# A change to a kernel

A Trainium2 kernel in Tile for eight cores. Each change is traced through the code before it is run; then its result is given, and at the end why.

## The inputs

From the reference program:

~~~python
kernel_name = 'mk_xattn_ffn_d1_seqx_r8_f20e63'
~~~

The reference program's inputs, by name, type and shape, before any split over the cores:

~~~text
x: bfloat16 [16, 128, 256]
fside_S2_0: bfloat16 [128]
ctx_2048: bfloat16 [16, 128, 256]
L0_xattn_k: bfloat16 [16, 256]
L0_ffn_w_gate: bfloat16 [256, 8]
L0_ffn_w1: bfloat16 [8, 256, 512]
L0_ffn_w3: bfloat16 [8, 256, 512]
L0_ffn_w2: bfloat16 [8, 512, 256]
~~~

## The kernel

This version passes the check below.

~~~python
import numpy as np
import ml_dtypes
from concourse import mybir
import concourse.bass as bass
from concourse.libnrt import PhysicalAddress, logical_to_physical_core_id
from concourse.kernels.custom_comms.operand import get_peer_info
F32 = mybir.dt.float32
BF = mybir.dt.bfloat16
ALU = mybir.AluOpType
AF = mybir.ActivationFunctionType
CORES = ("core_a", "core_b", "hbm")
EPS = 1e-5
C = 64
LIMIT_BITS = 0x42800000
def input_shard_spec():
    return {
        "x": (None, CORES, None),
        "ctx_2048": (None, CORES, None),
        "fside_S2_0": (CORES,),
        "L0_xattn_k": (CORES, None),
    }
def phys_of(arm, q):
    lg = arm.logical - arm.logical % 8 + q
    return PhysicalAddress.from_phys(logical_to_physical_core_id(lg, arm.node_id_4), node_id=arm.node_id_4)
def const_table():
    t = np.zeros((128, 128 * 4 + 64 + 8), np.float32)
    p = np.arange(128)[:, None]
    m = np.arange(128)[None, :]
    t[:, 0:128] = p == m
    t[:, 128:256] = p + m == 127
    t[:, 256:384] = (p % 16) == (m % 16)
    t[:, 384:512] = p <= m
    t[:, 512:576] = np.arange(1, 65)[None, :]
    t[:, 576:584] = -2e-7 * np.arange(8)[None, :]
    return t.astype(ml_dtypes.bfloat16)
def kernel(tc, ins, outs):
    nc = tc.nc
    x, ctx, kk, bias = ins["x"], ins["ctx_2048"], ins["L0_xattn_k"], ins["fside_S2_0"]
    wg, w1, w3, w2 = ins["L0_ffn_w_gate"], ins["L0_ffn_w1"], ins["L0_ffn_w3"], ins["L0_ffn_w2"]
    out = outs[0]
    V = nc.vector
    ctab = nc.inline_tensor(const_table())
    zero = nc.inline_tensor(np.zeros((2, 128), ml_dtypes.bfloat16))
    with (
        tc.sbuf_pool(name="const", bufs=1) as cp,
        tc.sbuf_pool(name="work", bufs=2) as wp,
        tc.tile_pool(name="dr", bufs=1, space=bass.MemoryType.DRAM) as dp,
        tc.psum_pool(name="pbig", bufs=4) as pbig,
        tc.psum_pool(name="pt", bufs=2) as pt,
        tc.psum_pool(name="pacc", bufs=1) as pacc,
    ):
        pad = dp.tile([2, 384], BF, name="pad")
        ct = cp.tile([128, 584], BF, name="ct")
        sk = cp.tile([128, 2], BF, name="sk")
        wgs = cp.tile([128, 2, 8], BF, name="wgs")
        xs = [cp.tile([128, 256], BF, name="xs%d" % h) for h in range(2)]
        cs = [cp.tile([128, 256], BF, name="cs%d" % h) for h in range(2)]
        def rows(t, h):
            return t[:, h * 8:(h + 1) * 8, :].rearrange("b i l -> i b l")
        nc.scalar.dma_start(out=pad[:, 128:384], in_=kk[:, :])
        nc.sync.dma_start(out=xs[0][:], in_=rows(x, 0))
        nc.gpsimd.dma_start(out=pad[:, 0:128], in_=zero[:, :])
        nc.sync.dma_start(out=cs[0][:], in_=rows(ctx, 0))
        nc.gpsimd.dma_start(out=ct[:, 0:256], in_=ctab[:, 0:256])
        nc.sync.dma_start(out=xs[1][:], in_=rows(x, 1))
        nc.sync.dma_start(out=cs[1][:], in_=rows(ctx, 1))
        w1s = [cp.tile([128, 2, 2, 512], BF, name="w1s%d" % q) for q in range(4)]
        for h in range(2):
            nc.gpsimd.dma_start(out=sk[:, h:h + 1], in_=bias[h * 8:h * 8 + 8].unsqueeze(1).unsqueeze(2).to_broadcast([8, 16, 1]))
        nc.gpsimd.dma_start(out=ct[:, 256:584], in_=ctab[:, 256:584])
        nc.gpsimd.dma_start(out=wgs[:], in_=wg[:, :].rearrange("(k p) e -> p k e", p=128))
        nc.scalar.preload_act_table_set("natural_log_exp_and_others")
        warm = cp.tile([128, 512], BF, name="warm")
        V.memset(warm[:].bitcast(mybir.dt.uint32), 0)
        epsb = cp.tile([128, 1], F32, name="epsb")
        V.memset(epsb[:], EPS)
        ones = cp.tile([128, 128], BF, name="ones")
        V.memset(ones[:], 1.0 / 256)
        rcv = [cp.tile([128, 8, 256], BF, name="rcv%d" % h) for h in range(2)]
        V.memset(rcv[0][:].bitcast(mybir.dt.uint32), 0)
        V.memset(rcv[1][:, 0:4, :].bitcast(mybir.dt.uint32), 0)
        nc.scalar.copy(rcv[1][:, 4:8, :].rearrange("p c l -> p (c l)").bitcast(F32).rearrange("p (a n) -> p a n", a=2), warm[:].bitcast(F32).unsqueeze(1).to_broadcast([128, 2, 256]))
        with tc.collective(replica_groups=[list(range(8))], shared_outs=[rcv[0][:], rcv[1][:]], sems=2) as cc, tc.manual_schedule():
            body(tc, nc, cp, wp, dp, pbig, pt, pacc, rcv, cc, ctab, pad, ct, sk, wgs, xs, cs, warm, epsb, ones,
                 w1s, w1, w3, w2, out)
def body(tc, nc, cp, wp, dp, pbig, pt, pacc, rcv, cc, ctab, pad, ct, sk, wgs, xs, cs, warm, epsb, ones, w1s, w1, w3, w2, out):
    V, S, T, G, D = nc.vector, nc.scalar, nc.tensor, nc.gpsimd, nc.sync
    gt = [cp.tile([128, 256], BF, name="gt%d" % h) for h in range(2)]
    gn = [cp.tile([128, 256], BF, name="gn%d" % h) for h in range(2)]
    w3s = [cp.tile([128, 2, 2, 512], BF, name="w3s%d" % q) for q in range(4)]
    w2s = [cp.tile([128, 2, 4, 256], BF, name="w2s%d" % q) for q in range(4)]
    def load_w(q):
        D.dma_start(out=w1s[q][:], in_=w1[2 * q:2 * q + 2].rearrange("e (k p) i -> p e k i", p=128))
        D.dma_start(out=w3s[q][:], in_=w3[2 * q:2 * q + 2].rearrange("e (k p) i -> p e k i", p=128))
        D.dma_start(out=w2s[q][:], in_=w2[2 * q:2 * q + 2].rearrange("e (k p) i -> p e k i", p=128))
    for h in range(2):
        p0 = pad[:]
        D.dma_start(out=gt[h][:], in_=bass.AP(p0.tensor, p0.offset + h * 384 + 1, [[1, 128], [1, 256]]))
    for q in range(4):
        load_w(q)
    ident = ct[:, 0:128]
    flipm = ct[:, 128:256]
    bmask = ct[:, 256:384]
    tri = ct[:, 384:512]
    iota1 = ct[:, 512:576]
    tie = ct[:, 576:584]
    skf = cp.tile([128, 2], F32, name="skf")
    mh = [cp.tile([128, 128], BF, name="mh%d" % h) for h in range(2)]
    acc = [pacc.tile([128, 512], F32, name="acc%d" % h) for h in range(2)]
    res = [cp.tile([128, 256], F32, name="res%d" % h) for h in range(2)]
    xn = [cp.tile([128, 256], BF, name="xn%d" % h) for h in range(2)]
    P = [[cp.tile([128, 2, C], BF, name="P%d%d" % (h, q)) for q in range(4)] for h in range(2)]
    PTs = [cp.tile([128, 4, 128], BF, name="PTs%d" % h) for h in range(2)]
    wgh = cp.tile([128, 2, 2, 8], BF, name="wgh")
    z = [dict(), dict()]
    def warmup(n, w=512):
        wt = pbig.tile([128, 512], F32, name="wt", tag="big")
        for i in range(n):
            T.matmul(wt[:, 0:w], warm[:, 0:128], warm[:, 0:w], start=True, stop=True)
    def ln_stats(h):
        st = wp.tile([128, 6], F32, name="st")
        mv = wp.tile([128, 2], F32, name="mv")
        rs = wp.tile([128, 1], F32, name="rs")
        V.bn_stats(st[:], xs[h][:])
        z[h].update(st=st, mv=mv, rs=rs)
    def ln_rs(h):
        st, mv, rs = z[h]["st"], z[h]["mv"], z[h]["rs"]
        V.bn_aggr(mv[:], st[:])
        S.activation(rs[:], mv[:, 1:2], AF.Ln, bias=epsb[:])
        S.activation(rs[:], rs[:], AF.Exp, scale=-0.5)
    def ln_apply(h, E=V):
        v = cp.tile([128, 256], BF, name="v%d" % h)
        E.tensor_scalar(out=v[:], in0=xs[h][:], scalar1=z[h]["mv"][:, 0:1], scalar2=z[h]["rs"][:, 0:1], op0=ALU.subtract, op1=ALU.mult)
        z[h]["v"] = v
    def trans(h, src, name, evac):
        tp = pt.tile([128, 2, 128], BF, name="tp", tag="t")
        for s in range(2):
            T.transpose(tp[:, s, :], src[:, s * 128:(s + 1) * 128], ident)
        o = cp.tile([128, 2, 128], BF, name="%s%d" % (name, h))
        evac(o[:], tp[:])
        z[h][name] = o
    def toeplitz(h, evac):
        gp = pt.tile([128, 256], F32, name="gp", tag="t")
        T.matmul(gp[:], flipm, gt[h][:], start=True, stop=True)
        evac(gn[h][:], gp[:])
    def gate_mean():
        gm = acc[1][:, 256:264]
        for s in range(2):
            T.matmul(gm, ones[:], wgs[:, s, :], start=s == 0, stop=s == 1)
        z[0]["gm"] = gm
    def gate_prep():
        wf = wp.tile([128, 2, 8], F32, name="wf")
        V.tensor_tensor(out=wf[:], in0=wgs[:], in1=z[0]["gm"].unsqueeze(1).to_broadcast([128, 2, 8]), op=ALU.subtract)
        G.tensor_scalar(out=wf[:], in0=wf[:], scalar1=1.0 / 30.0, scalar2=None, op0=ALU.mult)
        G.tensor_copy(wgh[:, 0], wf[:])
        G.tensor_tensor(out=wgh[:, 1], in0=wf[:], in1=wgh[:, 0], op=ALU.subtract)
    def kvm(h, s, E=V):
        kv = cp.tile([128, 8, 8, 16], BF, name="kv%d%d" % (h, s))
        E.tensor_tensor(
            out=kv[:],
            in0=z[h]["vT"][:, s, :].rearrange("p (i b) -> p i b", i=8).unsqueeze(2).to_broadcast([128, 8, 8, 16]),
            in1=z[h]["cT"][:, s, :].rearrange("p (j b) -> p j b", j=8).unsqueeze(1).to_broadcast([128, 8, 8, 16]),
            op=ALU.mult)
        z[h]["kv%d" % s] = kv
    def vxm(h, E=G):
        vx = wp.tile([128, 256], BF, name="vx")
        E.tensor_tensor(out=vx[:], in0=z[h]["v"][:], in1=cs[h][:], op=ALU.mult)
        z[h]["vx"] = vx
    def upm(h):
        up = pt.tile([128, 256], F32, name="up", tag="t")
        T.matmul(up[:], mh[h][:], z[h]["vx"][:], start=True, stop=True)
        z[h]["up"] = up
    def pum(h):
        pu = wp.tile([128, 256], BF, name="pu")
        V.tensor_tensor(out=pu[:], in0=z[h]["up"][:], in1=cs[h][:], op=ALU.mult)
        z[h]["pu"] = pu
    def resid(h):
        T.matmul(acc[h][:, 0:256], ident, xs[h][:], start=True, stop=False)
    def skipsum(h):
        T.matmul(acc[h][:, 0:256], ident, z[h]["pu"][:], start=False, stop=False)
    def conv(h, s, c):
        y = pbig.tile([128, 4, 8, 16], F32, name="y", tag="big")
        def sl(t):
            return z[h]["kv%d" % t][:, 4 * c:4 * c + 4].rearrange("p i j b -> p (i j b)")
        yo = y[:].rearrange("p i j b -> p (i j b)")
        if s == 0:
            T.matmul(yo, gn[h][:, 0:128], sl(0), start=True, stop=True)
        else:
            T.matmul(yo, gn[h][:, 128:256], sl(0), start=True, stop=False)
            T.matmul(yo, gn[h][:, 0:128], sl(1), start=False, stop=True)
        z[h]["y%d%d" % (s, c)] = y
    def ycopy(h, s, c):
        yb = wp.tile([128, 4, 8, 16], BF, name="yb", bufs=4)
        S.copy(yb[:], z[h]["y%d%d" % (s, c)][:])
        z[h]["y%d%d" % (s, c)] = yb
    def prod(h, s, c):
        src = z[h]["y%d%d" % (s, c)]
        pr = wp.tile([128, 4, 8, 16], BF, name="pr", bufs=4)
        V.tensor_tensor(
            out=pr[:], in0=src[:],
            in1=z[h]["cT"][:, s, c * 64:(c + 1) * 64].rearrange("p (i b) -> p i b", i=4).unsqueeze(2).to_broadcast([128, 4, 8, 16]),
            op=ALU.mult)
        z[h]["pr%d%d" % (s, c)] = pr
    def isum(h, s, c, last=False):
        pr = z[h]["pr%d%d" % (s, c)]
        for i in range(4):
            T.matmul(acc[h][:, s * 128:(s + 1) * 128], pr[:, i].rearrange("p j b -> p (j b)"), ident, start=False, stop=last and i == 3)
    def r_sb(h):
        sb = wp.tile([128, 256], BF, name="sb")
        S.copy(sb[:], acc[h][:, 0:256])
        z[h]["sb"] = sb
    def r_res(h):
        S.copy(res[h][:], acc[h][:, 0:256])
    def r_stats(h):
        sb = z[h]["sb"]
        st = wp.tile([128, 6], F32, name="st2")
        mv = wp.tile([128, 2], F32, name="mv2")
        V.bn_stats(st[:], sb[:])
        z[h].update(mv2=mv, st2=st)
    def r_aggr(h):
        V.bn_aggr(z[h]["mv2"][:], z[h]["st2"][:])
    def r_trans(h, evac=S.copy):
        trans(h, z[h]["sb"], "sT", evac)
    def r_logits(h):
        lg = acc[h][:, 256:264]
        for s in range(2):
            for u in range(2):
                T.matmul(lg, z[h]["sT"][:, s, :], wgh[:, u, s, :], start=s == 0 and u == 0, stop=s == 1 and u == 1)
        z[h]["lg"] = lg
    def r_pick(h, fill=()):
        fill = list(fill)
        def gap():
            if fill:
                fill.pop(0)()
        mv, lg = z[h]["mv2"], z[h]["lg"]
        I32 = mybir.dt.int32
        ve, nv, y0, a1, y1, a2, y2 = [wp.tile([128, 1], F32, name="nw%d" % i) for i in range(7)]
        nr, m8 = [wp.tile([128, 8], F32, name="rt%d" % i) for i in range(2)]
        mask = wp.tile([128, 8], BF, name="mask")
        V.tensor_scalar(out=ve[:], in0=mv[:, 1:2], scalar1=EPS, scalar2=None, op0=ALU.add)
        V.tensor_scalar(out=nv[:], in0=mv[:, 1:2], scalar1=EPS, scalar2=-0.5, op0=ALU.add, op1=ALU.mult)
        V.tensor_scalar(out=y0[:].bitcast(I32), in0=ve[:].bitcast(I32), scalar1=-0.5, scalar2=float(0x5F3759DF), op0=ALU.mult, op1=ALU.add)
        V.scalar_tensor_tensor(out=a1[:], in0=y0[:], scalar=nv[:, 0:1], in1=y0[:], op0=ALU.mult, op1=ALU.mult)
        V.scalar_tensor_tensor(out=nr[:], in0=lg, scalar=y0[:, 0:1], in1=tie, op0=ALU.mult, op1=ALU.add)
        V.scalar_tensor_tensor(out=y1[:], in0=a1[:], scalar=1.5008909, in1=y0[:], op0=ALU.add, op1=ALU.mult)
        gap()
        V.max(m8[:], nr[:])
        V.scalar_tensor_tensor(out=a2[:], in0=y1[:], scalar=nv[:, 0:1], in1=y1[:], op0=ALU.mult, op1=ALU.mult)
        V.tensor_scalar(out=mask[:], in0=nr[:], scalar1=m8[:, 1:2], scalar2=None, op0=ALU.is_ge)
        gap()
        V.scalar_tensor_tensor(out=y2[:], in0=a2[:], scalar=1.5000006, in1=y1[:], op0=ALU.add, op1=ALU.mult)
        gap()
        z[h].update(mask=mask, rs2=y2)
    def r_xn(h):
        V.tensor_scalar(out=xn[h][:], in0=z[h]["sb"][:], scalar1=z[h]["mv2"][:, 0:1], scalar2=z[h]["rs2"][:, 0:1], op0=ALU.subtract, op1=ALU.mult)
    def r_cum(h):
        cum = acc[h][:, 264:272]
        T.matmul(cum, tri, z[h]["mask"][:], start=True, stop=True)
        z[h]["cum"] = cum
    def r_key(h):
        key = wp.tile([128, 8], BF, name="key")
        V.tensor_tensor(out=key[:], in0=z[h]["cum"], in1=z[h]["mask"][:], op=ALU.mult)
        z[h]["key"] = key
    def r_tanh(h):
        t = wp.tile([128, 8], F32, name="rt2")
        S.activation(t[:], z[h]["lg"], AF.Tanh, scale=z[h]["rs2"][:, 0:1])
        z[h]["t"] = t
    def r_P(h, q, E=V):
        E.tensor_tensor(
            out=P[h][q][:],
            in0=iota1.unsqueeze(1).to_broadcast([128, 2, C]),
            in1=z[h]["key"][:, 2 * q:2 * q + 2].unsqueeze(2).to_broadcast([128, 2, C]),
            op=ALU.is_equal)
    def r_w0(h):
        t = z[h]["t"]
        tm, d = [wp.tile([128, 8], F32, name="rw%d" % i) for i in range(2)]
        V.max(tm[:], t[:])
        G.tensor_scalar(out=d[:], in0=t[:], scalar1=tm[:, 0:1], scalar2=None, op0=ALU.subtract)
        z[h]["d"] = d
    def r_w1(h):
        th, den = [wp.tile([128, 8], F32, name="rv%d" % i) for i in range(2)]
        S.activation(th[:], z[h]["d"][:], AF.Tanh, scale=15.0)
        G.tensor_scalar(out=den[:], in0=th[:], scalar1=-1.0, scalar2=1.0, op0=ALU.mult, op1=ALU.add)
        z[h].update(th=th, den=den)
    def r_w2(h):
        th, den = z[h]["th"], z[h]["den"]
        ed = wp.tile([128, 8], F32, name="ed")
        ssum = wp.tile([128, 1], F32, name="ssum")
        z[h].update(ed=ed, ssum=ssum)
        return [
            lambda: V.reciprocal(den[:], den[:]),
            lambda: V.scalar_tensor_tensor(out=ed[:], in0=th[:], scalar=1.0, in1=den[:], op0=ALU.add, op1=ALU.mult, accum_out=ssum[:]),
            lambda: V.reciprocal(ssum[:], ssum[:]),
        ]
    def r_w3(h):
        ed, ssum = z[h]["ed"], z[h]["ssum"]
        w = wp.tile([128, 8], BF, name="w")
        z[h]["w"] = w
        G.tensor_scalar(out=w[:], in0=ed[:], scalar1=ssum[:, 0:1], scalar2=None, op0=ALU.mult)
        PW = [wp.tile([128, 2, C], BF, name="PW%d" % q) for q in range(4)]
        for q in range(4):
            G.tensor_tensor(out=PW[q][:], in0=P[h][q][:], in1=w[:, 2 * q:2 * q + 2].unsqueeze(2).to_broadcast([128, 2, C]), op=ALU.mult)
        z[h]["PW"] = PW
    def r_PT(h):
        ptp = pt.tile([128, 4, 128], BF, name="ptp", tag="t")
        for q in range(4):
            T.transpose(ptp[:, q, :], z[h]["PW"][q][:].rearrange("p e c -> p (e c)"), ident)
        V.tensor_copy(PTs[h][:], ptp[:])
    U = [(0, 0), (1, 0), (2, 0), (0, 1), (1, 1), (3, 0), (2, 1), (3, 1)]
    f = {}
    def gather(k):
        if k >= len(U):
            return
        q, h = U[k]
        xgp = pt.tile([128, 2, 128], F32, name="xgp", tag="t")
        for s in range(2):
            T.matmul(xgp[:, s, :], xn[h][:, s * 128:(s + 1) * 128], P[h][q][:].rearrange("p e c -> p (e c)"), start=True, stop=True)
        xg = wp.tile([128, 2, 128], BF, name="xg", bufs=3)
        S.copy(xg[:], xgp[:])
        f[k, "xg"] = xg
    def hid(k, mid=None):
        if k >= len(U):
            return
        q, h = U[k]
        xg = f[k, "xg"]
        h1 = pbig.tile([128, 2, 4, C], F32, name="h1", tag="big")
        h3 = pbig.tile([128, 2, 4, C], F32, name="h3", tag="big")
        sg = wp.tile([128, 2, 4, C], BF, name="sg")
        for hp, ws in ((h1, w1s[q]), (h3, w3s[q])):
            for e in range(2):
                for ib in range(4):
                    for s in range(2):
                        T.matmul(hp[:, e, ib, :], ws[:, e, s, ib * 128:(ib + 1) * 128], xg[:, s, e * C:(e + 1) * C], start=s == 0, stop=s == 1)
            if hp is h1:
                S.activation(sg[:], h1[:], AF.Silu)
                if mid is not None:
                    mid()
        f[k, "h1"], f[k, "h3"], f[k, "sg"] = h1, h3, sg
    def gate(k):
        if (k, "hh") in f:
            return
        h3, sg = f[k, "h3"], f[k, "sg"]
        hh = wp.tile([128, 2, 4, C], BF, name="hh")
        V.tensor_tensor(out=hh[:], in0=h3[:], in1=sg[:], op=ALU.mult)
        f[k, "hh"] = hh
    def down(k):
        q, h = U[k]
        gate(k)
        hh = f[k, "hh"]
        yp = pt.tile([128, 256], F32, name="yp", tag="t")
        for ib in range(4):
            for e in range(2):
                T.matmul(yp[e * C:(e + 1) * C, :], hh[:, e, ib, :], w2s[q][:, e, ib, :], start=ib == 0, stop=ib == 3)
        ys = wp.tile([128, 256], BF, name="ys", bufs=4)
        S.copy(ys[:], yp[:])
        f[k, "ys"] = ys
    def scatter(k):
        if k < 0:
            return
        q, h = U[k]
        n = [u[1] for u in U[:k]].count(h)
        T.matmul(acc[h][:, 256:512], PTs[h][:, q, :], f[k, "ys"][:], start=n == 0, stop=n == 3)
    def count_over():
        cnt = acc[1][0:1, 272:288]
        for h in range(2):
            T.matmul(cnt[:, h * 8:(h + 1) * 8], tri[:, 127:128], z[h]["mask"][:], start=True, stop=True)
        most = wp.tile([1, 1], F32, name="most")
        V.tensor_reduce(out=most[:], in_=cnt, op=ALU.max, axis=mybir.AxisListType.X)
        z[0]["most"] = most
    def load_over():
        z[0]["over"] = nc.values_load(
            z[0]["most"][:].bitcast(mybir.dt.int32),
            engines=[mybir.EngineType.PE, mybir.EngineType.DVE, mybir.EngineType.Activation])
    xT = cp.tile([128, 2, 2, 128], BF, name="xT")
    wo = cp.tile([128, 2, 8], F32, name="wo")
    hho = cp.tile([128, 4, 256], BF, name="hho")
    sgo = cp.tile([128, 2, 256], BF, name="sgo")
    def late_tokens(n, k):
        with tc.If(z[0]["over"] > LIMIT_BITS):
            ha, hb = [f[k, i][:].rearrange("p e i c -> p (e i c)").rearrange("p (j t) -> p j t", j=2) for i in ("h1", "h3")]
            if n == 0:
                tp = f[k, "h1"][:].rearrange("p e i c -> p (e i c)").bitcast(BF).rearrange("p (h s t) -> p h s t", h=4, s=2)
                for h in range(2):
                    for s in range(2):
                        T.transpose(tp[:, h, s, :], xn[h][:, s * 128:(s + 1) * 128], ident)
                    S.copy(xT[:, :, h, :], tp[:, h])
                    V.scalar_tensor_tensor(out=wo[:, h, :], in0=z[h]["key"][:], scalar=float(C), in1=z[h]["w"][:], op0=ALU.is_gt, op1=ALU.mult)
            for q in (2 * n, 2 * n + 1):
                for e in range(2):
                    for ip in range(2):
                        for t, ws in ((ha, w1s[q]), (hb, w3s[q])):
                            for j in range(2):
                                ib = 2 * ip + j
                                for s in range(2):
                                    T.matmul(t[:, j, :], ws[:, e, s, ib * 128:(ib + 1) * 128], xT[:, s].rearrange("p h t -> p (h t)"), start=s == 0, stop=s == 1)
                        S.activation(sgo[:], ha, AF.Silu)
                        V.tensor_tensor(out=hho[:, 2 * ip:2 * ip + 2, :], in0=hb, in1=sgo[:], op=ALU.mult)
                    for h in range(2):
                        for ib in range(4):
                            T.matmul(ha[:, h, :], hho[:, ib, h * 128:(h + 1) * 128], w2s[q][:, e, ib, :], start=ib == 0, stop=ib == 3)
                        ex = 2 * q + e
                        V.scalar_tensor_tensor(out=res[h][:], in0=ha[:, h, :], scalar=wo[:, h, ex:ex + 1], in1=res[h][:], op0=ALU.mult, op1=ALU.add)
    def finish_half(h):
        V.tensor_tensor(out=rcv[h][:, 0, :], in0=acc[h][:, 256:512], in1=res[h][:], op=ALU.add)
        send(h)
    def send(h):
        for arm in tc.SwitchCoreId(engines=[mybir.EngineType.Pool]):
            r = arm.logical % 8
            if r != 0:
                info = get_peer_info(arm.pa, phys_of(arm, 0))
                cc.remote_dma(rcv[h][:, r, :], rcv[h][:, 0, :], remote_sem=cc.sems[h], pid=info.peer_pid,
                              routing_id=info.peer_routing_id, dma_engine_mask=info.peer_dma_mask)
            else:
                cc.wait_entry_barrier(synchronizes=[])
                tot = sum(bin(get_peer_info(phys_of(arm, q), arm.pa).peer_dma_mask).count("1") for q in range(1, 8))
                cc.wait_inc(cc.sems[h], tot, acquire=[rcv[h][:]])
        D.dma_start(
            out=out[:, :, :].rearrange("b (c h j) l -> h j b c l", c=8, h=2, j=8)[h],
            in_=rcv[h][:])
    warmup(7)
    ln_stats(0)
    ln_rs(0)
    ln_apply(0)
    trans(0, cs[0], "cT", S.copy)
    vxm(0, V)
    ln_stats(1)
    warmup(1, 128)
    trans(0, z[0]["v"], "vT", V.tensor_copy)
    ln_rs(1)
    G.tensor_copy(skf[:], sk[:])
    G.tensor_scalar(out=mh[0][:], in0=bmask, scalar1=skf[:, 0:1], scalar2=None, op0=ALU.mult)
    kvm(0, 0)
    toeplitz(0, S.copy)
    trans(1, cs[1], "cT", S.copy)
    kvm(0, 1)
    ln_apply(1, G)
    gate_mean()
    conv(0, 0, 0)
    conv(0, 0, 1)
    upm(0)
    ycopy(0, 0, 1)
    conv(0, 1, 0)
    gate_prep()
    pum(0)
    conv(0, 1, 1)
    prod(0, 0, 0)
    ycopy(0, 1, 0)
    ycopy(0, 1, 1)
    trans(1, z[1]["v"], "vT", S.copy)
    vxm(1)
    G.tensor_scalar(out=mh[1][:], in0=bmask, scalar1=skf[:, 1:2], scalar2=None, op0=ALU.mult)
    kvm(1, 1, G)
    resid(0)
    skipsum(0)
    isum(0, 0, 0)
    prod(0, 0, 1)
    isum(0, 0, 1)
    toeplitz(1, S.copy)
    prod(0, 1, 0)
    isum(0, 1, 0)
    prod(0, 1, 1)
    isum(0, 1, 1, True)
    kvm(1, 0)
    r_sb(0)
    r_res(0)
    resid(1)
    upm(1)
    r_stats(0)
    conv(1, 0, 0)
    r_trans(0)
    S.preload_act_table_set("silu_and_others")
    conv(1, 0, 1)
    r_aggr(0)
    pum(1)
    r_logits(0)
    skipsum(1)
    r_pick(0)
    r_cum(0)
    ycopy(1, 0, 0)
    ycopy(1, 0, 1)
    r_xn(0)
    r_key(0)
    r_P(0, 0)
    conv(1, 1, 0)
    gather(0)
    prod(1, 0, 0)
    r_P(0, 1)
    gather(1)
    prod(1, 0, 1)
    isum(1, 0, 0)
    conv(1, 1, 1)
    ycopy(1, 1, 0)
    ycopy(1, 1, 1)
    prod(1, 1, 0)
    prod(1, 1, 1)
    hid(0, lambda: isum(1, 0, 1))
    isum(1, 1, 0)
    isum(1, 1, 1, True)
    r_tanh(0)
    for q in range(2, 4):
        r_P(0, q)
    r_sb(1)
    gate(0)
    r_stats(1)
    r_w0(0)
    hid(1, lambda: r_trans(1, V.tensor_copy))
    r_w1(0)
    r_aggr(1)
    r_res(1)
    gather(2)
    r_logits(1)
    r_pick(1, r_w2(0))
    down(0)
    r_w3(0)
    hid(2, lambda: r_cum(1))
    gate(1)
    r_xn(1)
    r_key(1)
    r_P(1, 0)
    r_P(1, 1)
    count_over()
    down(1)
    gather(3)
    r_tanh(1)
    gate(2)
    for q in range(2, 4):
        r_P(1, q)
    r_w0(1)
    r_PT(0)
    hid(3)
    r_w1(1)
    for op in r_w2(1):
        op()
    r_w3(1)
    gather(4)
    down(2)
    scatter(0)
    scatter(1)
    load_over()
    hid(4)
    gather(5)
    down(3)
    scatter(2)
    late_tokens(0, 3)
    hid(5, lambda: r_PT(1))
    gather(6)
    down(4)
    scatter(3)
    hid(6)
    gather(7)
    down(5)
    scatter(4)
    hid(7)
    down(6)
    scatter(5)
    late_tokens(1, 6)
    finish_half(0)
    down(7)
    scatter(6)
    scatter(7)
    finish_half(1)
~~~

## The check

Each version is built for the chip and then run in the instruction-level simulator with its race detector on. The run must end, and the outputs must be finite and agree with the reference within bounds. A version can fail by a data race, a semaphore race, a deadlock, NaN or inf, wrong values, a read of memory that it has not written, or a refusal by the build. The simulator fills memory that was never written with NaN and refuses most reads of bytes that still belong to an earlier tile. Tile gives a tile its slot at its first write; tiles of one tag take their slots in the order in which the code first writes them, while other ready work may be reordered; a deadlock over slots is found when the kernel is built.

## Change 1, to the kernel above

~~~diff
--- before.py
+++ after.py
@@ -61,13 +61,12 @@
         nc.sync.dma_start(out=xs[0][:], in_=rows(x, 0))
         nc.gpsimd.dma_start(out=pad[:, 0:128], in_=zero[:, :])
         nc.sync.dma_start(out=cs[0][:], in_=rows(ctx, 0))
-        nc.gpsimd.dma_start(out=ct[:, 0:256], in_=ctab[:, 0:256])
+        nc.gpsimd.dma_start(out=ct[:, 0:384], in_=ctab[:, 0:384])
         nc.sync.dma_start(out=xs[1][:], in_=rows(x, 1))
         nc.sync.dma_start(out=cs[1][:], in_=rows(ctx, 1))
         w1s = [cp.tile([128, 2, 2, 512], BF, name="w1s%d" % q) for q in range(4)]
         for h in range(2):
             nc.gpsimd.dma_start(out=sk[:, h:h + 1], in_=bias[h * 8:h * 8 + 8].unsqueeze(1).unsqueeze(2).to_broadcast([8, 16, 1]))
-        nc.gpsimd.dma_start(out=ct[:, 256:584], in_=ctab[:, 256:584])
         nc.gpsimd.dma_start(out=wgs[:], in_=wg[:, :].rearrange("(k p) e -> p k e", p=128))
         nc.scalar.preload_act_table_set("natural_log_exp_and_others")
         warm = cp.tile([128, 512], BF, name="warm")
@@ -96,6 +95,7 @@
     for h in range(2):
         p0 = pad[:]
         D.dma_start(out=gt[h][:], in_=bass.AP(p0.tensor, p0.offset + h * 384 + 1, [[1, 128], [1, 256]]))
+    D.dma_start(out=ct[:, 384:584], in_=ctab[:, 384:584])
     for q in range(4):
         load_w(q)
     ident = ct[:, 0:128]
~~~

### Trace

1. The hunks, in order.
   - Hunk 1a: the gpsimd load of `ct[:, 0:256]` becomes `ct[:, 0:384]`, taking `ctab[:, 0:384]`.
   - Hunk 1b: the gpsimd load of `ct[:, 256:584]` is removed, after the two `sk` loads and before `wgs`.
   - Hunk 2: in `body`, after the two `gt` loads and before `load_w`, the SP queue gets `D.dma_start(out=ct[:, 384:584], in_=ctab[:, 384:584])`. No pool, tag, PSUM bank or shape changes.

2. Coverage. The table has 128*4+64+8 = 584 columns. The two writes cover 0:384 and 384:584, adjacent with no gap and no overlap. Views: `ident` 0:128, `flipm` 128:256 and `bmask` 256:384 come from the first load; `tri` 384:512, `iota1` 512:576 and `tie` 576:584 come from the second. No view straddles the boundary. Each is written before any read in code order: the second load stands before `warmup(7)` and everything after it.

3. Is `ctab` reachable inside `body`? The signature reads `def body(tc, nc, cp, wp, dp, pbig, pt, pacc, rcv, cc, ctab, pad, ct, ...`, and the call passes `rcv, cc, ctab, pad, ct` in the same places. `D` is bound by `V, S, T, G, D = nc.vector, nc.scalar, nc.tensor, nc.gpsimd, nc.sync` at the top of `body`. Names close.

4. Legality on the SP queue. Source `nc.inline_tensor(const_table())` is bf16 and `ct` is `BF`: no cast, so HWDGE is allowed by the Trainium skill's DMA page, which ties casts to GpSimd. Shapes are [128, 200] both sides. Each partition run is 400 bytes, start offset 768 bytes, a multiple of 2. The descriptor count is 128 over 16 engines, far below 65,535. The first load has 768-byte rows on gpsimd, also legal.

5. Does moving a write into the `tc.collective(...)`, `tc.manual_schedule()` region lose dependency tracking? The region already holds the `gt` loads and `load_w` on `D`, whose tiles `gt`, `w3s`, `w2s` are first written there and read by T afterward, with no explicit waits in the code. The tracked tile accesses produce the waits; the new load has the same form, a whole-tracked tile with a slice. Manual scheduling affects the order of issue, and the semaphores are still assigned from access history.

   `ct` is now written once outside the region and once inside. The outside write is followed by reads of `ident` in `trans(0, cs[0], "cT", S.copy)`, after the inside write in code order. If tracking is by whole tile, those reads merely wait for both loads; that costs time only. If by range, each waits for its own. Both are safe.

6. Could the second load wait on something that waits on it? On the SP queue it follows `xs`, `cs` and the two `gt` loads. The `gt` loads read `pad`, written by `nc.scalar.dma_start(out=pad[:, 128:384]...)` and `nc.gpsimd.dma_start(out=pad[:, 0:128]...)`. Neither of those depends on `ct`. So SP stalls for `pad`, then issues the `ct` load, then twelve weight loads. The weight tiles are bufs=1 with distinct names and first use, so no slot wait. No cycle.

7. Write-after-write on `ct`: bytes 0:768 and 768:1168 per partition are disjoint, so completion order between the gpsimd DMA and the SP DMA does not matter. With a coarse tracker an extra wait on the first load would appear in SP, which is harmless.

8. Readers across engines. First reader of `bmask`: `G.tensor_scalar(out=mh[0][:], in0=bmask, ...)`, Pool, covered by the gpsimd load's semaphore. Readers of the second load: `tie` in `r_pick(0)` on V, `tri` in `r_cum(0)` on T, `iota1` in `r_P(0, 0)` on V, and `tri[:, 127:128]` in `count_over`. All follow in code order, so each is a tracked read-after-write. Inside `tc.If`, `late_tokens` reads `ident` only, which is long since waited on.

9. Removed block: the old load carried no explicit wait. On gpsimd the queue is now `pad`, `ct`, `sk`, `sk`, `wgs`; nothing counted its position. The final `send` semaphores `cc.sems[h]` are raised by remote DMA, untouched. No DMA transposes are present, so the hang of remote writes against crossbar transposes does not arise.

10. Weighing. Values are unchanged, space is unchanged, and every column has one writer ahead of its readers. The riskiest new access is V's read of `tie` in `r_pick(0)`, now fed by an SP load issued inside the collective region; it is closed by `D.dma_start(out=ct[:, 384:584], in_=ctab[:, 384:584])` preceding it as a tracked write on `ct`. The forecast is a pass.

Verdict before the run: it passes the check (chance of passing: 95 in 100).

### Result

The version passed the check.

## Why change 1 passed

A near version read memory that it had not written, or went out of bounds:

~~~text
concourse.bass_interp.WorkerFailure: Worker process crashed during simulation: 1 (exit code 1), 2 (exit code 1), 3 (exit code 1), 4 (exit code 1), 5 (exit code 1), 6 (exit code 1), 7 (exit code 1), 8 (exit code 1)
Worker 1 raised RuntimeError: Attempt to read data for sbuf tensor ct_114 (id: 6) accessed memory that's uninitialized
(The other workers' errors are in this exception's `raised`, and on stderr.)
~~~

From that version to this one:

~~~diff
--- before.py
+++ after.py
@@ -96,4 +96,5 @@
         p0 = pad[:]
         D.dma_start(out=gt[h][:], in_=bass.AP(p0.tensor, p0.offset + h * 384 + 1, [[1, 128], [1, 256]]))
+    D.dma_start(out=ct[:, 384:584], in_=ctab[:, 384:584])
     for q in range(4):
         load_w(q)
~~~

The split could most easily have broken at columns 384:584. The gpsimd load now stops at `ct[:, 0:384]`, and the load of `ct[:, 256:584]` is gone, so `tri`, `iota1` and `tie` depend on one new line: `D.dma_start(out=ct[:, 384:584], in_=ctab[:, 384:584])`. The two ranges meet at 384 and end at 584, the width of `ct`. The new line stands before `r_pick(0)`, `r_cum(0)` and `r_P(0, 0)`, the first readers of `tie`, `tri` and `iota1`, and Tile orders those reads after the DMA from the tile's access history.

The near version differs only by lacking that line. Its run stopped with "Attempt to read data for sbuf tensor ct_114 (id: 6) accessed memory that's uninitialized". The message names the tensor, not the instruction; the first such read is likely `in1=tie` in `r_pick(0)`, since `ident`, `flipm` and `bmask` lie in the loaded 0:384. The deciding rule, that bytes must be written before they are read, comes from the check and the message; the column ranges come from the code.

On a chip. No chip run of this version is shown, and a pass in the simulator leaves that open.

The trace in hindsight. The forecast was right. Step 2 decided it: 0:384 plus 384:584 covers 584 columns, and the new load precedes every reader; step 8 listed those readers.
In step 8, "`late_tokens` reads `ident` only" speaks of the views of `ct`, and of those it holds.

Step 5's account of manual scheduling rested on builder code not printed; the result settles that doubt for the simulator.

To carry over. When one constant load is split or moved to another queue, add up the column ranges against the tile's width and confirm that each sliced view has its write ahead of its first reader.
